# A change to a kernel

A Trainium2 kernel in Tile for eight cores. Each change is traced through the code before it is run; then its result is given, and at the end why.

## The inputs

From the reference program:

~~~python
kernel_name = 'mk_prb_d1_jaxref_r8_09409d'
~~~

The reference program's inputs, by name, type and shape, before any split over the cores:

~~~text
L0_attn_x: bfloat16 [32, 256, 128]
L0_attn_Wq: bfloat16 [128, 128]
L0_attn_bq: bfloat16 [128]
L0_attn_Wk: bfloat16 [128, 128]
L0_attn_bk: bfloat16 [128]
L0_attn_Wv: bfloat16 [128, 128]
L0_attn_bv: bfloat16 [128]
L0_attn_Wo: bfloat16 [128, 128]
L0_attn_bo: bfloat16 [128]
L0_ffn_w_router: bfloat16 [128, 8]
L0_ffn_w1: bfloat16 [8, 128, 256]
L0_ffn_w3: bfloat16 [8, 128, 256]
L0_ffn_w2: bfloat16 [8, 256, 128]
L0_ffn_sw1: bfloat16 [128, 256]
L0_ffn_sw3: bfloat16 [128, 256]
L0_ffn_sw2: bfloat16 [256, 128]
~~~

## The kernel

This version passes the check below.

~~~python
import concourse.bass as bass
import concourse.tile as tile
from concourse import mybir
from concourse.libnrt import logical_to_physical_core_id, PhysicalAddress
from concourse.replica_groups import get_dma_mask_from_physical
from contextlib import ExitStack
BF = mybir.dt.bfloat16
F32 = mybir.dt.float32
ALU = mybir.AluOpType
ACT = mybir.ActivationFunctionType
AX = mybir.AxisListType
ET = mybir.EngineType
CH = [(0, 512), (512, 256), (768, 128), (896, 128)]
def input_shard_spec():
    return {"L0_attn_x": (("core_a", "core_b", "hbm"), None, None)}
def kernel(tc, ins, outs):
    nc = tc.nc
    ins = {k: (v if isinstance(v, bass.AP) else v[:]) for k, v in ins.items()}
    x = ins["L0_attn_x"]
    out = outs[0] if isinstance(outs[0], bass.AP) else outs[0][:]
    NT = 8
    with ExitStack() as ctx:
        ctx.enter_context(nc.allow_low_precision("bf16 data"))
        ctx.enter_context(nc.allow_non_contiguous_dma("weight layouts"))
        cp = ctx.enter_context(tc.sbuf_pool(name="const", bufs=1))
        wk = ctx.enter_context(tc.sbuf_pool(name="work", bufs=3))
        psb = ctx.enter_context(tc.psum_pool(name="psb", bufs=3))
        psm = ctx.enter_context(tc.psum_pool(name="psm", bufs=1))
        dr = ctx.enter_context(tc.tile_pool(name="dr", bufs=1, space=bass.MemoryType.DRAM))
        xs = cp.tile([128, NT, 128], BF, name="xs")
        xv = x.rearrange("b (i p) d -> p (b i) d", p=128)
        wnat = [cp.tile([128, 128], BF, name=f"wnat{j}") for j in range(4)]
        wr = cp.tile([128, 8], BF, name="wr")
        brow = cp.tile([1, 4, 128], BF, name="brow")
        w1 = cp.tile([128, 9, 256], BF, name="w1")
        w3 = cp.tile([128, 9, 256], BF, name="w3")
        w2 = cp.tile([128, 9, 2, 128], BF, name="w2")
        xr = [cp.tile([128, n], BF, name=f"xr{c}") for c, (_, n) in enumerate(CH)]
        order = ExitStack()
        order.enter_context(tc.manual_schedule(
            engines={ET.Activation, ET.PE, ET.DVE, ET.Pool, ET.SP}))
        def ldx(c):
            nc.sync.dma_start(out=xs[:, 2 * c:2 * c + 2, :], in_=xv[:, 2 * c:2 * c + 2, :])
        def ldb(j):
            nc.gpsimd.dma_start(out=brow[:, j, :], in_=ins["L0_attn_" + ("bq", "bk", "bv", "bo")[j]].unsqueeze(0))
        ldx(0)
        nc.scalar.dma_start(out=wnat[1][:], in_=ins["L0_attn_Wk"])
        nc.scalar.dma_start(out=wnat[0][:], in_=ins["L0_attn_Wq"])
        nc.scalar.preload_act_table_set("natural_log_exp_and_others")
        ldx(1)
        ldx(2)
        ldx(3)
        nc.sync.dma_start(out=wnat[2][:], in_=ins["L0_attn_Wv"])
        nc.sync.dma_start(out=wr[:], in_=ins["L0_ffn_w_router"])
        nc.sync.dma_start(out=w1[:, 8, :], in_=ins["L0_ffn_sw1"])
        nc.sync.dma_start(out=w3[:, 8, :], in_=ins["L0_ffn_sw3"])
        nc.sync.dma_start(out=wnat[3][:], in_=ins["L0_attn_Wo"])
        nc.sync.dma_start(out=w2[:, 8, :, :], in_=ins["L0_ffn_sw2"].rearrange("(c p) d -> p c d", p=128))
        for e0 in (0, 4):
            nc.sync.dma_start(out=w1[:, e0:e0 + 4, :], in_=ins["L0_ffn_w1"][e0:e0 + 4].rearrange("e d h -> d e h"))
            nc.sync.dma_start(out=w3[:, e0:e0 + 4, :], in_=ins["L0_ffn_w3"][e0:e0 + 4].rearrange("e d h -> d e h"))
            for e in range(e0, e0 + 4):
                nc.sync.dma_start(out=w2[:, e, :, :],
                                  in_=ins["L0_ffn_w2"][e].rearrange("(c p) d -> p c d", p=128))
        for c, (t0, n) in enumerate(CH):
            xc = x.flatten_outer_dims()[t0:t0 + n]
            if n == 128:
                for q in range(2):
                    nc.sync.dma_start(out=xr[c][64 * q:64 * q + 64], in_=xc[q:128:2])
            else:
                nc.sync.dma_start(out=xr[c][:], in_=xc.rearrange("(p q) d -> p (q d)", p=128))
        ident = cp.tile([128, 128], BF, name="ident")
        nc.gpsimd.memset(ident[:], 1.0)
        nc.gpsimd.affine_select(out=ident[:], in_=ident[:], pattern=[[-1, 128]], compare_op=ALU.is_equal,
                                fill=0.0, base=0, channel_multiplier=1)
        nhalf = cp.tile([128, 2], F32, name="nhalf")
        nc.gpsimd.memset(nhalf[:], -0.5)
        hm4 = cp.tile([128, 4, 4], F32, name="hm4")
        nc.gpsimd.memset(hm4[:], 1.0)
        nc.gpsimd.affine_select(out=hm4[:], in_=hm4[:], pattern=[[-8, 4], [-32, 4]], compare_op=ALU.is_ge,
                                fill=0.0, base=0, channel_multiplier=1)
        nc.gpsimd.affine_select(out=hm4[:], in_=hm4[:], pattern=[[8, 4], [32, 4]], compare_op=ALU.is_ge,
                                fill=0.0, base=7, channel_multiplier=-1)
        Pb = [cp.tile([128, 2, 6, 64], BF, name=f"P{k}") for k in range(14)]
        tri = cp.tile([128, 2, 2, 64], BF, name="tri")
        va = cp.tile([128, 4, 5, 16, 9], BF, name="va")
        for j in (1, 0, 2, 3):
            ldb(j)
        nc.gpsimd.memset(tri[:], 1.0)
        for o in (0, 64):
            nc.gpsimd.affine_select(out=tri[o:o + 64], in_=tri[o:o + 64], pattern=[[0, 2], [0, 2], [1, 64]],
                                    compare_op=ALU.is_ge, fill=0.0, base=0, channel_multiplier=-1)
        ones512 = cp.tile([128, 512], BF, name="ones512")
        nc.vector.memset(ones512[:], 1.0)
        epsc = cp.tile([128, 1], F32, name="epsc")
        nc.vector.memset(epsc[:], 1e-5)
        onesr = cp.tile([1, 128], BF, name="onesr")
        nc.vector.memset(onesr[:], 1.0)
        ones128 = cp.tile([128, 128], BF, name="ones128")
        nc.vector.memset(ones128[:], 1.0)
        for P in Pb:
            nc.vector.memset(P[:, :, 0], 0.0)
        nc.vector.memset(va[:].rearrange("p b s h d -> p (b s h) d")[:, :, 8:9], 1.0)
        wT = [cp.tile([128, 128], BF, name=f"wT{j}") for j in range(4)]
        bcol = cp.tile([128, 2], F32, name="bcol")
        bvb = cp.tile([128, 1], BF, name="bvb")
        hm = cp.tile([128, 4], F32, name="hm")
        def tmp(shape, dt, name):
            return psm.tile(shape, dt, tag="tmp", name=name)
        def tmp2(shape, dt, name):
            return psm.tile(shape, dt, tag="pv", name=name)
        def big(shape, dt, name):
            return psb.tile(shape, dt, tag="big", name=name)
        xn = cp.tile([128, NT, 128], BF, name="xn")
        xnT = cp.tile([128, 1024], BF, name="xnT")
        xT = cp.tile([128, 1024], BF, name="xT")
        mv = cp.tile([128, NT, 2], F32, name="mv")
        rstd = cp.tile([128, NT], F32, name="rstd")
        qT = cp.tile([128, 1024], BF, name="qT")
        kT = cp.tile([128, 1024], BF, name="kT")
        kM = cp.tile([128, 4, 1024], BF, name="kM")
        hold = {}
        def st(i):
            if i == 0:
                s_ = [wk.tile([128, 6], F32, name="st") for _ in range(2)]
                for j in range(2):
                    nc.vector.bn_stats(out=s_[j][:], in_=xs[:, j, :])
                for j in range(2):
                    nc.vector.bn_aggr(out=mv[:, j, :], in_=s_[j][:])
                return
            s_ = wk.tile([128, 6], F32, name="st")
            nc.vector.bn_stats(out=s_[:], in_=xs[:, i, :])
            nc.vector.bn_aggr(out=mv[:, i, :], in_=s_[:])
        def rs(b):
            if b == 0:
                lv = wk.tile([128, 2], F32, name="lv", bufs=1)
                nc.scalar.activation(lv[:], mv[:, 0:2, 1], ACT.Ln, bias=epsc[:])
                nc.scalar.activation(rstd[:, 0:2], lv[:], ACT.Exp, scale=-0.5)
                return
            ve = wk.tile([128, 2], F32, name="ve", bufs=4)
            nc.vector.tensor_scalar(out=ve[:], in0=mv[:, 2 * b:2 * b + 2, 1], scalar1=1e-5, scalar2=None, op0=ALU.add)
            nc.gpsimd.tensor_tensor(out=rstd[:, 2 * b:2 * b + 2], in0=ve[:], in1=nhalf[:], op=ALU.pow)
        def xnorm(b):
            for i in (2 * b, 2 * b + 1):
                nc.vector.tensor_scalar(out=xn[:, i, :], in0=xs[:, i, :], scalar1=mv[:, i, 0:1],
                                        scalar2=rstd[:, i:i + 1], op0=ALU.subtract, op1=ALU.mult)
        def T(key, src, i0, n, dst):
            hold[key] = dst
            for k in range(n):
                nc.tensor.transpose(dst[:, 128 * k:128 * k + 128], src[:, i0 + k, :], ident[:])
        def C(key, dst, i0, n):
            nc.vector.tensor_copy(out=dst[:, 128 * i0:128 * (i0 + n)], in_=hold.pop(key))
        def Ca3(t):
            nc.vector.tensor_copy(out=aT[:, 768:1024].rearrange("d (c q p) -> d c q p", c=2, q=2),
                                  in_=t.rearrange("d (c p q) -> d c q p", c=2, q=2))
        def Wt(j):
            if j != 0:
                hold["pw"] = big([128, 3, 128], BF, "pw")
            pw = hold["pw"]
            nc.tensor.transpose(pw[:, j, :], wnat[j][:], ident[:])
            nc.scalar.copy(wT[j][:], pw[:, j, :])
        def pb():
            hold["pb"] = big([128, 2], F32, "pb")
            for j in (1, 0):
                nc.tensor.matmul(hold["pb"][:, j:j + 1], lhsT=brow[:, j, :], rhs=onesr[:, 0:1], start=True, stop=True)
        def Cpb():
            nc.vector.tensor_copy(out=bcol[:], in_=hold["pb"][:])
        def Pkq(b):
            sl = slice(256 * b, 256 * b + 256)
            if b == 0:
                pk = big([128, 256], F32, "pk")[:]
                pq = big([128, 256], F32, "pq")[:]
            else:
                pkq = tmp([128, 2, 256], F32, "pkq")
                pk, pq = pkq[:, 0, :], pkq[:, 1, :]
            hold["kq"] = pk, pq
            nc.tensor.matmul(pk, lhsT=wT[1][:], rhs=xnT[:, sl], start=True, stop=True)
            nc.tensor.matmul(pq, lhsT=wT[0][:], rhs=xnT[:, sl], start=True, stop=True)
        def Ckq(b):
            sl = slice(256 * b, 256 * b + 256)
            pk, pq = hold["kq"]
            for o in (0, 128):
                nc.vector.tensor_scalar(out=kM[:, 0, o:o + 128], in0=pk[:, o:o + 128], scalar1=bcol[:, 1:2],
                                        scalar2=hm[:, 0:1], op0=ALU.add, op1=ALU.mult)
            nc.scalar.activation(qT[:, sl], pq, ACT.Identity, bias=bcol[:, 0:1])
            Ck(b)
        def Ck(b):
            nc.vector.tensor_scalar(out=kT[:, 256 * b:256 * b + 256], in0=hold["kq"][0], scalar1=bcol[:, 1:2],
                                    scalar2=None, op0=ALU.add)
        def Cq(b):
            nc.vector.tensor_scalar(out=qT[:, 256 * b:256 * b + 256], in0=hold["kq"][1], scalar1=bcol[:, 0:1],
                                    scalar2=None, op0=ALU.add)
        def mk(b, a):
            sl = slice(256 * b, 256 * b + 256)
            nc.vector.tensor_scalar(out=kM[:, a, sl], in0=kT[:, sl], scalar1=hm[:, a:a + 1], scalar2=None,
                                    op0=ALU.mult)
        def Pv(b):
            hold["v"] = v = tmp([128, 2, 128], F32, "pvp")
            t0 = 256 * b
            nc.tensor.matmul(v[:, 0, :], lhsT=xnT[:, t0:t0 + 128], rhs=wT[2][:], start=True, stop=True)
            nc.tensor.matmul(v[0:64, 1, :], lhsT=xnT[:, t0 + 192:t0 + 256], rhs=wT[2][:], start=True, stop=True)
            nc.tensor.matmul(v[64:128, 1, :], lhsT=xnT[:, t0 + 128:t0 + 192], rhs=wT[2][:], start=True, stop=True)
        def vh():
            return hold["v"][:].rearrange("p i (h d) -> p i h d", h=16)
        def Cl(b):
            nc.vector.tensor_copy(out=va[0:64, b, 0:4:3, :, 0:8], in_=vh()[0:64])
        def Ch(b):
            nc.vector.tensor_copy(out=va[64:128, b, 1:3, :, 0:8], in_=vh()[64:128])
        def Cn(b):
            nc.vector.tensor_copy(out=va[:, b, 4, :, 0:8], in_=vh()[:, 0])
        def vz(b):
            for rows, zero in ((slice(0, 64), slice(1, 3)), (slice(64, 128), slice(0, 4, 3))):
                nc.gpsimd.memset(va[rows, b, zero].rearrange("p s h d -> p s (h d)"), 0.0)
        cwd = dr.tile([2, 8, 4, 128], BF, name="cwd")
        cwB = cp.tile([128, 8, 1024], BF, name="cwB")
        xe = cp.tile([128, 8, 1024], BF, name="xe")
        B88 = [128, NT, 8]
        lp = cp.tile([128, NT + 1, 8], F32, name="lp")
        lg = cp.tile(B88, F32, name="lg")
        top = cp.tile(B88, F32, name="top")
        cw = cp.tile(B88, F32, name="cw")
        ge = cp.tile(B88, F32, name="ge")
        cs = cp.tile([128, NT], F32, name="cs")
        cwb = cp.tile([128, 2, 8, 4], BF, name="cwb")
        cwT = cp.tile([64, 128], BF, name="cwT")
        def pr():
            p_ = hold["pr"] = tmp([128, NT + 1, 8], F32, "pr")
            for i in range(NT):
                nc.tensor.matmul(p_[:, i, :], lhsT=xT[:, 128 * i:128 * i + 128], rhs=wr[:], start=True, stop=True)
            nc.tensor.matmul(p_[:, NT, :], lhsT=ones128[:], rhs=wr[:], start=True, stop=True)
        def rda():
            nc.vector.tensor_copy(out=lp[:], in_=hold["pr"][:])
            nc.vector.tensor_tensor(out=lg[:], in0=mv[:, :, 0:1].to_broadcast(B88),
                                    in1=lp[:, NT:NT + 1, :].to_broadcast(B88), op=ALU.mult)
            nc.vector.tensor_tensor(out=lg[:], in0=lp[:, 0:NT, :], in1=lg[:], op=ALU.subtract)
        def rdb():
            for k in range(NT):
                nc.vector.max(out=top[:, k, :], in_=lg[:, k, :])
        def rdc():
            nc.vector.tensor_tensor(out=cw[:], in0=lg[:], in1=top[:, :, 0:1].to_broadcast(B88), op=ALU.subtract)
            nc.vector.tensor_tensor(out=ge[:], in0=lg[:], in1=top[:, :, 1:2].to_broadcast(B88), op=ALU.is_ge)
            nc.vector.tensor_tensor(out=cw[:], in0=cw[:], in1=rstd[:].unsqueeze(2).to_broadcast(B88), op=ALU.mult)
        def rx():
            nc.scalar.activation(cw[:], cw[:], ACT.Exp)
        def r1():
            nc.vector.tensor_tensor(out=cw[:], in0=cw[:], in1=ge[:], op=ALU.mult)
            nc.vector.tensor_reduce(out=cs[:], in_=cw[:], axis=AX.X, op=ALU.add)
            nc.vector.reciprocal(out=cs[:], in_=cs[:])
            nc.vector.tensor_tensor(out=cwb[:].rearrange("p c e i -> p c i e"),
                                    in0=cw[:].rearrange("p (c i) e -> p c i e", c=2),
                                    in1=cs[:].rearrange("p (c i) -> p c i", c=2).unsqueeze(3)
                                    .to_broadcast([128, 2, 4, 8]), op=ALU.mult)
        def pc():
            hold["pc"] = tmp([64, 128], BF, "pc")
            nc.tensor.transpose(hold["pc"][:], cwb[:].rearrange("p c e i -> p (c e i)"), ident[:])
        def Cpc():
            nc.vector.tensor_copy(out=cwT[:], in_=hold.pop("pc")[:])
            nc.sync.dma_start(out=cwd[:].rearrange("c e i p -> (c e i) p"), in_=cwT[:])
            for c, e0, e1 in ((0, 0, 3), (0, 3, 8), (1, 0, 8)):
                nc.sync.dma_start(out=cwB[:, e0:e1, 512 * c:512 * c + 512],
                                  in_=cwd[c, e0:e1].rearrange("e i p -> e (i p)").unsqueeze(0)
                                  .to_broadcast([128, e1 - e0, 512]))
        def mkxe(c, e, eng):
            sl = slice(512 * c, 512 * c + 512)
            eng.tensor_tensor(out=xe[:, e, sl], in0=xnT[:, sl], in1=cwB[:, e, sl], op=ALU.mult)
        at = cp.tile([128, NT, 128], BF, name="at")
        aT = cp.tile([128, 1024], BF, name="aT")
        recs = cp.tile([128, 4, 2, 16], F32, name="recs")
        Ps, pvs = {}, {}
        def warm():
            if "warm" not in hold:
                hold["warm"] = tmp2([128, 128], F32, "warm")
            nc.tensor.matmul(hold["warm"][:], lhsT=ones128[:], rhs=ones512[:, 0:128], start=True, stop=True)
        def fill():
            for _ in range(4):
                nc.tensor.matmul(spare[1], lhsT=ones128[:], rhs=ones512[:, 0:96], start=True, stop=True)
        def S(p):
            ps = [big([128, 2, 512], F32, "ps") for _ in range(2)]
            b, a = p // 4, p % 4
            lo, hi = slice(0, 64), slice(64, 128)
            m = ((lo, slice(64, 320), slice(0, 64), slice(0, 256)), (hi, slice(64, 192), slice(128, 192), slice(128, 256)),
                 (hi, slice(192, 320), slice(64, 128), slice(128, 256)), (lo, slice(0, 64), slice(192, 256), slice(192, 256)),
                 (hi, slice(0, 64), slice(64, 128), slice(64, 128)))
            for ss, ms in (((0, 1), (0, 1)), ((2, 3), (0, 1)), ((0, 1, 2, 3), (2,)), ((0, 1, 2, 3), (3, 4))):
                for j in ms:
                    rows, cols, kr, qr = m[j]
                    for s in ss:
                        r = slice(32 * s, 32 * s + 32)
                        nc.tensor.matmul(ps[s // 2][rows, s % 2, cols], lhsT=kM[r, a, 256 * b:256 * b + 256][:, kr],
                                         rhs=qT[r, 256 * b:256 * b + 256][:, qr], start=True, stop=True)
            for sp in range(2):
                u = 2 * p + sp
                P = Pb[u % len(Pb)]
                nc.scalar.activation(P[:, :, 1:6].rearrange("p j c q -> p j (c q)"), ps[sp][:, :, 0:320], ACT.Exp,
                                     scale=8 ** -0.5)
        def M(u, eng):
            dg = Pb[u % len(Pb)][:, :, 1:3]
            eng.tensor_tensor(out=dg, in0=dg, in1=tri[:], op=ALU.mult)
        spare = {}
        def mkpv(b):
            t = psm.tile([128, 512], F32, tag="pv", name="pv")
            pvs[b] = t[:, 0:288].rearrange("p (i h d) -> p i h d", i=2, h=16)
            spare[0] = t[:, 288:416].bitcast(BF)
            spare[1] = t[:, 416:512]
        def PV(p):
            b, a = p // 4, p % 4
            if b not in pvs:
                mkpv(b)
            pv = pvs[b]
            for sp in range(2):
                P = Pb[(2 * p + sp) % len(Pb)]
                for j in range(2):
                    h = 4 * (2 * sp + j) + a
                    v = va[:, b, :, h, :]
                    Pj = P[:, j].rearrange("p c q -> p (c q)")
                    nc.tensor.matmul(pv[:, :, h, :], lhsT=Pj[:, 128:256], rhs=v[:, 0:3:2], start=True, stop=False)
                    nc.tensor.matmul(pv[:, :, h, :], lhsT=Pj[:, 0:128], rhs=v[:, 1:4:2], start=False, stop=False)
                    nc.tensor.matmul(pv[:, 1, h, :], lhsT=Pj[:, 256:384], rhs=v[:, 4], start=False, stop=True)
        def N(b):
            pv = pvs[b]
            rec = recs[:, b]
            nc.vector.reciprocal(out=rec, in_=pv[:, :, :, 8])
            nc.vector.tensor_tensor(out=at[:, 2 * b:2 * b + 2, :].rearrange("p i (h d) -> p i h d", h=16),
                                    in0=pv[:, :, :, 0:8], in1=rec.unsqueeze(3).to_broadcast([128, 2, 16, 8]),
                                    op=ALU.mult)
        okc = cp.tile([128, 32], F32, name="okc")
        okb = cp.tile([128, 1], BF, name="okb")
        ecol = cp.tile([128, 384], F32, name="ecol")
        flag = cp.tile([1, 1], mybir.dt.int32, name="flag")
        def ck(b):
            rf = recs[:, b].rearrange("p i h -> p (i h)")
            if b == 0:
                nc.vector.memset(okc[:], 1.0)
            nc.vector.scalar_tensor_tensor(out=okc[:], in0=rf, scalar=1e-30, in1=okc[:], op0=ALU.is_ge, op1=ALU.mult)
            nc.vector.scalar_tensor_tensor(out=okc[:], in0=rf, scalar=1e25, in1=okc[:], op0=ALU.is_le, op1=ALU.mult)
        def ok():
            nc.vector.tensor_reduce(out=okb[:], in_=okc[:], axis=AX.X, op=ALU.min)
        def check2():
            pf = tmp2([1, 1], F32, "pf")
            nc.tensor.matmul(pf[:], lhsT=okb[:], rhs=ones128[:, 0:1], start=True, stop=True)
            nc.vector.tensor_scalar(out=flag[:], in0=pf[:], scalar1=127.5, scalar2=None, op0=ALU.is_lt)
        def exact():
            rv = nc.values_load(flag[0:1, 0:1], min_val=0, max_val=1)
            with tc.If(rv > 0):
                hm16 = wk.tile([128, 16], F32, name="hm16", bufs=1)
                nc.gpsimd.memset(hm16[:], 1.0)
                nc.gpsimd.affine_select(out=hm16[:], in_=hm16[:], pattern=[[-8, 16]], compare_op=ALU.is_ge,
                                        fill=0.0, base=0, channel_multiplier=1)
                nc.gpsimd.affine_select(out=hm16[:], in_=hm16[:], pattern=[[8, 16]], compare_op=ALU.is_ge,
                                        fill=0.0, base=7, channel_multiplier=-1)
                nc.gpsimd.memset(ecol[:], 2.718281828459045)
                with tc.For_i(0, 64, 1) as i:
                    b, h = i // 16, i % 16
                    kst = wk.tile([128, 256], BF, name="kst", bufs=1)
                    qst = wk.tile([128, 256], BF, name="qst", bufs=1)
                    vst = wk.tile([128, 2, 9], BF, name="vst", bufs=1)
                    nc.vector.tensor_scalar(out=kst[:], in0=kT[:, bass.ds(b * 256, 256)],
                                            scalar1=hm16[:, bass.ds(h, 1)], scalar2=None, op0=ALU.mult)
                    nc.vector.tensor_copy(out=qst[:], in_=qT[:, bass.ds(b * 256, 256)])
                    for j, r, sl_ in ((0, slice(0, 128), 4), (1, slice(0, 64), 3), (1, slice(64, 128), 2)):
                        nc.vector.tensor_copy(out=vst[r, j], in_=va[r, bass.ds(b, 1), sl_, bass.ds(h, 1), :]
                                              .rearrange("p b h d -> p (b h d)"))
                    sc = tmp2([128, 512], F32, "sc")
                    nc.tensor.matmul(sc[:, 0:128], lhsT=qst[:, 0:128], rhs=kst[:, 0:128], start=True, stop=True)
                    nc.tensor.matmul(sc[:, 128:384], lhsT=qst[:, 128:256], rhs=kst[:], start=True, stop=True)
                    ss = wk.tile([128, 384], F32, name="ss", bufs=1)
                    nc.vector.tensor_scalar(out=ss[:], in0=sc[:, 0:384], scalar1=8 ** -0.5, scalar2=None, op0=ALU.mult)
                    for o in (0, 256):
                        nc.gpsimd.affine_select(out=ss[:, o:o + 128], in_=ss[:, o:o + 128], pattern=[[-1, 128]],
                                                compare_op=ALU.is_ge, fill=-1e30, base=0, channel_multiplier=1)
                    mx = wk.tile([128, 2], F32, name="mx", bufs=1)
                    P = wk.tile([128, 384], BF, name="Px", bufs=1)
                    for j, (o, w) in enumerate(((0, 128), (128, 256))):
                        nc.vector.tensor_reduce(out=mx[:, j:j + 1], in_=ss[:, o:o + w], axis=AX.X, op=ALU.max)
                        nc.vector.tensor_scalar(out=ss[:, o:o + w], in0=ss[:, o:o + w], scalar1=mx[:, j:j + 1],
                                                scalar2=-100.0, op0=ALU.subtract, op1=ALU.max)
                    nc.gpsimd.tensor_tensor(out=P[:], in0=ecol[:], in1=ss[:], op=ALU.pow)
                    pT = tmp2([128, 384], BF, "pT")
                    PT = wk.tile([128, 384], BF, name="PT", bufs=1)
                    Pw = wk.tile([128, 128], BF, name="Pw", bufs=1)
                    nc.vector.tensor_copy(out=Pw[:, 0:64], in_=P[:, 320:384])
                    nc.vector.tensor_copy(out=Pw[:, 64:128], in_=P[:, 256:320])
                    for o, P_ in ((0, P[:, 0:128]), (128, P[:, 128:256]), (256, Pw[:])):
                        nc.tensor.transpose(pT[:, o:o + 128], P_, ident[:])
                    nc.vector.tensor_copy(out=PT[:], in_=pT[:])
                    o2 = tmp2([128, 2, 9], F32, "o2")
                    nc.tensor.matmul(o2[:, 0], lhsT=PT[:, 0:128], rhs=vst[:, 0], start=True, stop=True)
                    nc.tensor.matmul(o2[:, 1], lhsT=PT[:, 128:256], rhs=vst[:, 0], start=True, stop=False)
                    nc.tensor.matmul(o2[:, 1], lhsT=PT[:, 256:384], rhs=vst[:, 1], start=False, stop=True)
                    rx = wk.tile([128, 2], F32, name="rx", bufs=1)
                    nc.vector.reciprocal(out=rx[:], in_=o2[:, :, 8])
                    ax = wk.tile([128, 2, 8], BF, name="ax", bufs=1)
                    nc.vector.tensor_tensor(out=ax[:], in0=o2[:, :, 0:8],
                                            in1=rx[:].unsqueeze(2).to_broadcast([128, 2, 8]), op=ALU.mult)
                    nc.vector.tensor_copy(out=at[:, bass.ds(b * 2, 2), bass.ds(h * 8, 8)], in_=ax[:])
                pt = tmp2([128, 1024], BF, "pt")[:]
                T("x", at, 0, 8, pt)
                nc.vector.tensor_copy(out=aT[:, 0:768], in_=pt[:, 0:768])
                Ca3(pt[:, 768:1024])
        pieces = []
        for c, (_, n) in enumerate(CH):
            items = [(e, hh) for e in (8, 0, 1, 2, 3, 4, 5, 6, 7) for hh in range(2)]
            w = 512 // n
            pieces += [(c, items[j:j + w]) for j in range(0, len(items), w)]
        py, gs = {}, {}
        brow2 = cp.tile([1, 128], BF, name="brow2")
        def H(k):
            c, items = pieces[k]
            t0, n = CH[c]
            sl = slice(t0, t0 + n)
            def cols(t):
                return t[:, sl].rearrange("k (p q) -> k q p", q=2) if n == 128 else t[:, sl]
            w = n * len(items)
            ph = big([128, 2, 512], F32, "ph")
            for i, (e, hh) in enumerate(items):
                nc.tensor.matmul(ph[:, 0, n * i:n * i + n], lhsT=w1[:, e, 128 * hh:128 * hh + 128], rhs=cols(xnT),
                                 start=True, stop=True)
            for i, (e, hh) in enumerate(items):
                src3 = cols(xnT) if e == 8 else cols(xe[:, e])
                nc.tensor.matmul(ph[:, 1, n * i:n * i + n], lhsT=w3[:, e, 128 * hh:128 * hh + 128], rhs=src3,
                                 start=True, stop=True)
            g = wk.tile([128, 512], BF, name="g", bufs=8)
            gs[k] = g
            sg = wk.tile([128, 512], BF, name="sg", bufs=4)
            nc.scalar.activation(sg[:, 0:w], ph[:, 0, 0:w], ACT.Silu)
            nc.vector.tensor_tensor(out=g[:, 0:w], in0=sg[:, 0:w], in1=ph[:, 1, 0:w], op=ALU.mult)
        mine = [cp.tile([128, n], BF, name=f"mine{c}") for c, (_, n) in enumerate(CH)]
        def Y(k):
            c, items = pieces[k]
            t0, n = CH[c]
            m = n // 128
            if items[0] == (8, 0):
                py[c] = psm.tile([128, m, 128], F32, tag="pv" if c % 2 else "tmp", name="py")
                nc.tensor.matmul(py[c][:], lhsT=onesr[:], rhs=brow2[:].unsqueeze(1).to_broadcast([1, m, 128]),
                                 start=True, stop=False)
            g = gs.pop(k)
            last = items[-1] == (7, 1)
            if last:
                for q in range(m):
                    nc.tensor.matmul(py[c][:, q, :], lhsT=aT[:, t0 + q:t0 + n:m], rhs=wT[3][:],
                                     start=False, stop=False)
            for i, (e, hh) in enumerate(items):
                for q in range(m):
                    nc.tensor.matmul(py[c][:, q, :], lhsT=g[:, n * i + q:n * i + n:m], rhs=w2[:, e, hh, :],
                                     start=False, stop=(e, hh) == (7, 1) and q == m - 1)
            if last:
                nc.vector.tensor_tensor(out=mine[c][:], in0=xr[c][:],
                                        in1=py[c][:].rearrange("p q d -> p (q d)"), op=ALU.add)
                send(c)
        rows = [64 if n == 128 else 128 for _, n in CH]
        every = [cp.tile([r, 8, 128 * n // r], BF, name=f"every{c}") for c, ((_, n), r) in enumerate(zip(CH, rows))]
        outr = out.flatten_outer_dims().rearrange("(r t) d -> r t d", r=8)
        ov = [outr[:, t0:t0 + n].rearrange("r (p q) d -> p r (q d)", p=r) for (t0, n), r in zip(CH, rows)]
        cc = ctx.enter_context(tc.collective(replica_groups=[list(range(8))],
                                             shared_outs=[e[:] for e in every], sems=len(CH)))
        def send(c):
            recv = cc.sems[c]
            if CH[c][1] == 128:
                for q in range(2):
                    (nc.scalar if c == len(CH) - 1 else nc.sync).dma_start(
                        out=ov[c][:, 0, 128 * q:128 * q + 128], in_=mine[c][64 * q:64 * q + 64])
            else:
                nc.sync.dma_start(out=ov[c][:, 0], in_=mine[c][:])
            for arm in tc.SwitchCoreId([ET.Pool, ET.SP]):
                rank = arm.logical % 8
                if rank == 0:
                    cc.wait_entry_barrier(synchronizes=[every[c][:]])
                    cc.wait_inc(recv, 7 * 4, acquire=[every[c][:]])
                    nc.sync.dma_start(out=ov[c][:, 1:8], in_=every[c][:, 1:8])
                else:
                    root = logical_to_physical_core_id(arm.logical - rank, arm.node_id_4, trn_type="TRN2")
                    mask = get_dma_mask_from_physical(arm.pa.phys, root)
                    engines = [e for e in range(16) if mask >> e & 1]
                    pa = PhysicalAddress.from_phys(root)
                    parts = [(every[c][:, rank], mine[c][:])]
                    if CH[c][1] == 128:
                        parts = [(every[c][:, rank, 128 * q:128 * q + 128], mine[c][64 * q:64 * q + 64])
                                 for q in range(2)]
                    w = 4 // len(parts)
                    for q, (dst, src) in enumerate(parts):
                        use = sum(1 << engines[(4 * rank + w * q + k) % len(engines)] for k in range(w))
                        cc.remote_dma(dst, src, remote_sem=recv, pid=pa.pnc, routing_id=pa.rid, dma_engine_mask=use)
        def bv():
            hold["bv"] = tmp([128, 1], F32, "pbv")
            nc.tensor.matmul(hold["bv"][:], lhsT=brow[:, 2, :], rhs=onesr[:, 0:1], start=True, stop=True)
        def Cbv():
            nc.vector.tensor_copy(out=bvb[:], in_=hold.pop("bv")[:])
        def bo():
            hold["bo"] = tmp([1, 128], F32, "pbo")
            nc.tensor.matmul(hold["bo"][:], lhsT=onesr[:, 0:1], rhs=brow[:, 3, :], start=True, stop=False)
            nc.tensor.matmul(hold["bo"][:], lhsT=bvb[:], rhs=wT[3][:], start=False, stop=True)
        def Cbo():
            nc.vector.tensor_copy(out=brow2[:], in_=hold.pop("bo")[:])
        wnat3 = wnat[3][:].unsqueeze(1)
        Wt(1)
        nc.vector.tensor_reduce(out=hm[:], in_=hm4[:], axis=AX.X, op=ALU.max)
        warm()
        warm()
        warm()
        T("xT", xs, 0, 4, tmp([128, 512], BF, "pt")[:])
        warm()
        warm()
        warm()
        warm()
        warm()
        st(0)
        rs(0)
        st(2)
        Wt(0)
        warm()
        pb()
        warm()
        st(3)
        C("xT", xT, 0, 4)
        xnorm(0)
        rs(1)
        Cpb()
        warm()
        warm()
        T("x0", xn, 0, 2, tmp([128, 256], BF, "pt")[:])
        warm()
        warm()
        warm()
        warm()
        Wt(2)
        st(4)
        warm()
        warm()
        vz(1)
        C("x0", xnT, 0, 2)
        st(5)
        Pkq(0)
        warm()
        xnorm(1)
        warm()
        Pv(0)
        warm()
        warm()
        warm()
        Ckq(0)
        vz(0)
        Cl(0)
        Cn(0)
        mkpv(0)
        T("x1", xn, 2, 2, spare[0])
        S(0)
        Ch(0)
        mk(0, 1)
        rs(2)
        fill()
        st(6)
        T("xT", xs, 4, 4, tmp([128, 512], BF, "pt")[:])
        C("x1", xnT, 2, 2)
        S(1)
        M(0, nc.gpsimd)
        fill()
        C("xT", xT, 4, 4)
        M(1, nc.gpsimd)
        mk(0, 2)
        M(3, nc.gpsimd)
        Pkq(1)
        S(2)
        st(7)
        xnorm(2)
        fill()
        T("x2", xn, 4, 2, spare[0])
        fill()
        mk(0, 3)
        S(3)
        Cq(1)
        rs(3)
        Ck(1)
        pr()
        C("x2", xnT, 4, 2)
        mk(1, 0)
        mk(1, 3)
        mk(1, 1)
        PV(0)
        S(4)
        rda()
        Pkq(2)
        M(2, nc.gpsimd)
        xnorm(3)
        PV(1)
        Ck(2)
        S(5)
        Cq(2)
        fill()
        mk(1, 2)
        M(4, nc.gpsimd)
        fill()
        fill()
        Pv(1)
        M(5, nc.gpsimd)
        M(7, nc.gpsimd)
        rdb()
        Cl(1)
        M(8, nc.gpsimd)
        M(6, nc.gpsimd)
        S(6)
        rdc()
        Ch(1)
        M(11, nc.gpsimd)
        PV(2)
        rx()
        T("x3", xn, 6, 2, spare[0])
        M(10, nc.gpsimd)
        Cn(1)
        mk(2, 0)
        fill()
        fill()
        M(12, nc.gpsimd)
        fill()
        C("x3", xnT, 6, 2)
        mk(2, 1)
        S(7)
        bv()
        fill()
        PV(3)
        S(8)
        Cbv()
        M(9, nc.gpsimd)
        r1()
        M(14, nc.gpsimd)
        Pkq(3)
        N(0)
        S(9)
        PV(4)
        Ck(3)
        Cq(3)
        PV(5)
        M(13, nc.gpsimd)
        mk(2, 2)
        M(15, nc.vector)
        pc()
        T("a0", at, 0, 2, spare[0])
        S(10)
        vz(2)
        mk(3, 1)
        Cpc()
        M(17, nc.gpsimd)
        fill()
        mk(3, 2)
        Pv(3)
        PV(6)
        M(18, nc.gpsimd)
        mk(2, 3)
        Ch(3)
        Cl(3)
        Cn(3)
        S(11)
        fill()
        mk(3, 0)
        PV(7)
        mk(3, 3)
        Pv(2)
        S(12)
        C("a0", aT, 0, 2)
        M(20, nc.gpsimd)
        N(1)
        S(13)
        M(16, nc.gpsimd)
        Ch(2)
        Cl(2)
        fill()
        Cn(2)
        fill()
        PV(8)
        M(19, nc.vector)
        M(24, nc.gpsimd)
        T("w3", wnat3, 0, 1, tmp([128, 128], BF, "pt")[:])
        S(14)
        M(23, nc.vector)
        ck(0)
        nc.vector.tensor_copy(out=wT[3][:], in_=hold.pop("w3"))
        M(26, nc.vector)
        ck(1)
        M(21, nc.gpsimd)
        PV(9)
        M(28, nc.gpsimd)
        M(25, nc.gpsimd)
        bo()
        M(22, nc.vector)
        Cbo()
        fill()
        M(29, nc.vector)
        S(15)
        mkxe(0, 2, nc.vector)
        PV(10)
        PV(11)
        T("a1", at, 2, 2, spare[0])
        M(27, nc.gpsimd)
        N(2)
        vz(3)
        C("a1", aT, 2, 2)
        mkxe(0, 5, nc.gpsimd)
        mkxe(0, 1, nc.vector)
        mkxe(0, 0, nc.vector)
        H(0)
        H(1)
        M(30, nc.gpsimd)
        PV(12)
        H(2)
        ck(2)
        PV(13)
        PV(14)
        H(3)
        T("a2", at, 4, 2, spare[0])
        H(4)
        C("a2", aT, 4, 2)
        Y(0)
        H(5)
        mkxe(0, 4, nc.gpsimd)
        Y(1)
        Y(2)
        H(6)
        M(31, nc.gpsimd)
        H(7)
        mkxe(0, 3, nc.gpsimd)
        mkxe(0, 7, nc.gpsimd)
        PV(15)
        N(3)
        H(8)
        Y(3)
        mkxe(0, 6, nc.gpsimd)
        for e in range(8):
            mkxe(1, e, nc.gpsimd)
        H(9)
        Y(4)
        H(10)
        T("a3", at, 6, 2, spare[0])
        ck(3)
        Y(5)
        Ca3(hold.pop("a3"))
        Y(6)
        ok()
        H(11)
        Y(7)
        Y(8)
        H(12)
        check2()
        H(13)
        Y(9)
        H(14)
        exact()
        Y(10)
        H(15)
        H(16)
        H(17)
        Y(11)
        Y(12)
        Y(13)
        Y(14)
        n = len(pieces)
        for k in range(18, n):
            H(k)
            Y(k - 3)
        for k in range(n - 3, n):
            Y(k)
        order.close()
~~~

## The check

Each version is built for the chip and then run in the instruction-level simulator with its race detector on. The run must end, and the outputs must be finite and agree with the reference within bounds. A version can fail by a data race, a semaphore race, a deadlock, NaN or inf, wrong values, a read of memory that it has not written, or a refusal by the build. The simulator fills memory that was never written with NaN and refuses most reads of bytes that still belong to an earlier tile. Tile gives a tile its slot at its first write; tiles of one tag take their slots in the order in which the code first writes them, while other ready work may be reordered; a deadlock over slots is found when the kernel is built. The race detector takes semaphore waits and drains, with what follows from them, as order. Queue order serves between TensorE's matmuls and transposes, except in the row-tile case below; on another engine it does not order a compute instruction's write after an earlier compute instruction's read, whatever the distance. It also counts as data races, when nothing orders them, two engines on one PSUM bank and 32-partition quadrant, reads included; two matmuls from different row tiles of one tiling mode into one bank and quadrant; and two Pool instructions in which different Q7 cores both read or both write the same 16 partitions, the cores being counted from each operand's start partition. A wait on an engine's compute instruction covers its earlier compute instructions. Most reads of SBUF or PSUM bytes last written under another tensor's name are refused, padding included.

## Change 1, to the kernel above

~~~diff
--- before.py
+++ after.py
@@ -94,10 +94,7 @@
         nc.vector.memset(ones512[:], 1.0)
         epsc = cp.tile([128, 1], F32, name="epsc")
         nc.vector.memset(epsc[:], 1e-5)
-        onesr = cp.tile([1, 128], BF, name="onesr")
-        nc.vector.memset(onesr[:], 1.0)
-        ones128 = cp.tile([128, 128], BF, name="ones128")
-        nc.vector.memset(ones128[:], 1.0)
+        onesr, ones128 = ones512[0:1, 0:128], ones512[:, 0:128]
         for P in Pb:
             nc.vector.memset(P[:, :, 0], 0.0)
         nc.vector.memset(va[:].rearrange("p b s h d -> p (b s h) d")[:, :, 8:9], 1.0)
@@ -492,259 +489,259 @@
         def Cbo():
             nc.vector.tensor_copy(out=brow2[:], in_=hold.pop("bo")[:])
         wnat3 = wnat[3][:].unsqueeze(1)
+        vz(2)
+        st(0)
         Wt(1)
+        warm()
+        warm()
+        T("xT", xs, 0, 4, tmp([128, 512], BF, "pt")[:])
+        warm()
+        warm()
+        rs(0)
+        warm()
+        st(2)
+        vz(3)
+        warm()
+        st(3)
+        warm()
+        Wt(0)
+        vz(1)
+        warm()
+        C("xT", xT, 0, 4)
+        warm()
+        warm()
+        xnorm(0)
+        warm()
+        Wt(2)
+        warm()
+        T("x0", xn, 0, 2, tmp([128, 256], BF, "pt")[:])
+        warm()
+        pb()
+        warm()
         nc.vector.tensor_reduce(out=hm[:], in_=hm4[:], axis=AX.X, op=ALU.max)
-        warm()
-        warm()
-        warm()
-        T("xT", xs, 0, 4, tmp([128, 512], BF, "pt")[:])
-        warm()
-        warm()
-        warm()
-        warm()
-        warm()
-        st(0)
-        rs(0)
-        st(2)
-        Wt(0)
-        warm()
-        pb()
-        warm()
-        st(3)
-        C("xT", xT, 0, 4)
-        xnorm(0)
+        st(4)
+        warm()
+        warm()
+        C("x0", xnT, 0, 2)
+        warm()
+        Pkq(0)
+        warm()
+        warm()
+        st(5)
+        Cpb()
+        warm()
+        warm()
         rs(1)
-        Cpb()
-        warm()
-        warm()
-        T("x0", xn, 0, 2, tmp([128, 256], BF, "pt")[:])
-        warm()
-        warm()
-        warm()
-        warm()
-        Wt(2)
-        st(4)
-        warm()
-        warm()
-        vz(1)
-        C("x0", xnT, 0, 2)
-        st(5)
-        Pkq(0)
+        rs(2)
+        Ckq(0)
         warm()
         xnorm(1)
-        warm()
-        Pv(0)
-        warm()
-        warm()
-        warm()
-        Ckq(0)
+        T("xT", xs, 4, 4, tmp([128, 512], BF, "pt")[:])
         vz(0)
-        Cl(0)
-        Cn(0)
+        C("xT", xT, 4, 4)
+        mk(0, 1)
+        mk(0, 2)
+        st(6)
+        S(0)
+        warm()
         mkpv(0)
         T("x1", xn, 2, 2, spare[0])
-        S(0)
+        Pv(0)
+        S(1)
+        C("x1", xnT, 2, 2)
+        fill()
+        M(0, nc.gpsimd)
+        fill()
+        M(2, nc.gpsimd)
+        S(2)
+        Cn(0)
+        M(1, nc.gpsimd)
+        fill()
         Ch(0)
-        mk(0, 1)
-        rs(2)
-        fill()
-        st(6)
-        T("xT", xs, 4, 4, tmp([128, 512], BF, "pt")[:])
-        C("x1", xnT, 2, 2)
-        S(1)
-        M(0, nc.gpsimd)
-        fill()
-        C("xT", xT, 4, 4)
-        M(1, nc.gpsimd)
-        mk(0, 2)
+        Cl(0)
+        mk(0, 3)
+        fill()
+        xnorm(2)
+        Pkq(1)
+        st(7)
+        S(3)
+        Ck(1)
+        rs(3)
+        T("x2", xn, 4, 2, spare[0])
+        M(5, nc.gpsimd)
+        Cq(1)
+        PV(0)
+        mk(1, 0)
+        mk(1, 1)
+        pr()
+        S(4)
         M(3, nc.gpsimd)
-        Pkq(1)
-        S(2)
-        st(7)
-        xnorm(2)
-        fill()
-        T("x2", xn, 4, 2, spare[0])
-        fill()
-        mk(0, 3)
-        S(3)
-        Cq(1)
-        rs(3)
-        Ck(1)
-        pr()
         C("x2", xnT, 4, 2)
-        mk(1, 0)
-        mk(1, 3)
-        mk(1, 1)
-        PV(0)
-        S(4)
+        fill()
+        fill()
+        mk(1, 2)
         rda()
+        rdb()
         Pkq(2)
-        M(2, nc.gpsimd)
-        xnorm(3)
-        PV(1)
         Ck(2)
+        M(4, nc.gpsimd)
+        M(7, nc.gpsimd)
+        rdc()
         S(5)
         Cq(2)
         fill()
-        mk(1, 2)
-        M(4, nc.gpsimd)
+        PV(1)
+        mk(1, 3)
+        PV(2)
+        xnorm(3)
+        M(8, nc.gpsimd)
+        rx()
+        mk(2, 1)
+        S(6)
+        fill()
+        M(6, nc.gpsimd)
         fill()
         fill()
         Pv(1)
-        M(5, nc.gpsimd)
-        M(7, nc.gpsimd)
-        rdb()
+        S(7)
+        M(9, nc.gpsimd)
+        M(12, nc.gpsimd)
+        T("x3", xn, 6, 2, spare[0])
+        fill()
+        mk(2, 3)
+        PV(3)
         Cl(1)
-        M(8, nc.gpsimd)
-        M(6, nc.gpsimd)
-        S(6)
-        rdc()
+        fill()
+        mk(2, 0)
+        Cn(1)
+        S(8)
         Ch(1)
+        C("x3", xnT, 6, 2)
+        N(0)
+        Pkq(3)
+        S(9)
+        M(14, nc.vector)
+        mk(2, 2)
+        M(10, nc.gpsimd)
+        PV(4)
         M(11, nc.gpsimd)
-        PV(2)
-        rx()
-        T("x3", xn, 6, 2, spare[0])
-        M(10, nc.gpsimd)
-        Cn(1)
-        mk(2, 0)
-        fill()
-        fill()
-        M(12, nc.gpsimd)
-        fill()
-        C("x3", xnT, 6, 2)
-        mk(2, 1)
-        S(7)
-        bv()
-        fill()
-        PV(3)
-        S(8)
-        Cbv()
-        M(9, nc.gpsimd)
         r1()
-        M(14, nc.gpsimd)
-        Pkq(3)
-        N(0)
-        S(9)
-        PV(4)
+        fill()
+        PV(5)
+        S(10)
+        M(13, nc.gpsimd)
         Ck(3)
+        fill()
+        T("a0", at, 0, 2, spare[0])
         Cq(3)
-        PV(5)
-        M(13, nc.gpsimd)
-        mk(2, 2)
-        M(15, nc.vector)
+        mk(3, 3)
+        fill()
+        M(15, nc.gpsimd)
+        fill()
+        M(17, nc.gpsimd)
         pc()
-        T("a0", at, 0, 2, spare[0])
-        S(10)
-        vz(2)
+        mk(3, 0)
+        Cpc()
+        S(11)
+        mk(3, 2)
+        PV(6)
+        M(18, nc.vector)
         mk(3, 1)
-        Cpc()
-        M(17, nc.gpsimd)
-        fill()
-        mk(3, 2)
-        Pv(3)
-        PV(6)
-        M(18, nc.gpsimd)
-        mk(2, 3)
-        Ch(3)
-        Cl(3)
-        Cn(3)
-        S(11)
-        fill()
-        mk(3, 0)
-        PV(7)
-        mk(3, 3)
         Pv(2)
         S(12)
         C("a0", aT, 0, 2)
+        M(16, nc.gpsimd)
+        PV(7)
+        Ch(2)
+        Cn(2)
+        S(13)
+        Cl(2)
+        T("w3", wnat3, 0, 1, tmp([128, 128], BF, "pt")[:])
+        N(1)
+        nc.vector.tensor_copy(out=wT[3][:], in_=hold.pop("w3"))
+        M(19, nc.vector)
+        M(23, nc.gpsimd)
+        M(21, nc.vector)
+        PV(8)
+        M(24, nc.vector)
+        bv()
+        S(14)
+        T("a1", at, 2, 2, spare[0])
+        PV(9)
+        ck(0)
+        Cbv()
+        ck(1)
+        Pv(3)
+        C("a1", aT, 2, 2)
         M(20, nc.gpsimd)
-        N(1)
-        S(13)
-        M(16, nc.gpsimd)
-        Ch(2)
-        Cl(2)
-        fill()
-        Cn(2)
-        fill()
-        PV(8)
-        M(19, nc.vector)
-        M(24, nc.gpsimd)
-        T("w3", wnat3, 0, 1, tmp([128, 128], BF, "pt")[:])
-        S(14)
-        M(23, nc.vector)
-        ck(0)
-        nc.vector.tensor_copy(out=wT[3][:], in_=hold.pop("w3"))
-        M(26, nc.vector)
-        ck(1)
-        M(21, nc.gpsimd)
-        PV(9)
-        M(28, nc.gpsimd)
-        M(25, nc.gpsimd)
-        bo()
-        M(22, nc.vector)
-        Cbo()
-        fill()
-        M(29, nc.vector)
+        M(22, nc.gpsimd)
+        Cl(3)
         S(15)
+        Ch(3)
+        M(27, nc.gpsimd)
+        Cn(3)
+        PV(10)
+        M(25, nc.vector)
+        PV(11)
+        N(2)
         mkxe(0, 2, nc.vector)
-        PV(10)
-        PV(11)
-        T("a1", at, 2, 2, spare[0])
-        M(27, nc.gpsimd)
-        N(2)
-        vz(3)
-        C("a1", aT, 2, 2)
-        mkxe(0, 5, nc.gpsimd)
+        M(26, nc.gpsimd)
+        M(28, nc.vector)
+        mkxe(0, 0, nc.vector)
+        M(29, nc.gpsimd)
         mkxe(0, 1, nc.vector)
-        mkxe(0, 0, nc.vector)
+        ck(2)
         H(0)
+        M(31, nc.gpsimd)
         H(1)
-        M(30, nc.gpsimd)
         PV(12)
         H(2)
-        ck(2)
         PV(13)
-        PV(14)
+        bo()
+        mkxe(0, 5, nc.gpsimd)
+        Cbo()
         H(3)
         T("a2", at, 4, 2, spare[0])
+        M(30, nc.gpsimd)
         H(4)
+        PV(14)
+        mkxe(0, 3, nc.gpsimd)
+        H(5)
+        Y(0)
+        PV(15)
         C("a2", aT, 4, 2)
-        Y(0)
-        H(5)
+        mkxe(0, 6, nc.gpsimd)
+        H(6)
+        H(7)
+        N(3)
+        Y(1)
+        H(8)
         mkxe(0, 4, nc.gpsimd)
-        Y(1)
         Y(2)
-        H(6)
-        M(31, nc.gpsimd)
-        H(7)
-        mkxe(0, 3, nc.gpsimd)
+        H(9)
+        Y(3)
+        H(10)
+        Y(4)
+        T("a3", at, 6, 2, spare[0])
+        ck(3)
         mkxe(0, 7, nc.gpsimd)
-        PV(15)
-        N(3)
-        H(8)
-        Y(3)
-        mkxe(0, 6, nc.gpsimd)
         for e in range(8):
             mkxe(1, e, nc.gpsimd)
-        H(9)
-        Y(4)
-        H(10)
-        T("a3", at, 6, 2, spare[0])
-        ck(3)
+        Ca3(hold.pop("a3"))
+        ok()
         Y(5)
-        Ca3(hold.pop("a3"))
+        H(11)
         Y(6)
-        ok()
-        H(11)
-        Y(7)
-        Y(8)
         H(12)
         check2()
         H(13)
-        Y(9)
+        Y(7)
+        Y(8)
         H(14)
         exact()
+        Y(9)
+        H(15)
         Y(10)
-        H(15)
         H(16)
         H(17)
         Y(11)
~~~

### Trace

1. Diff, in order.
 - Setup: tiles `onesr` and `ones128` and their two DVE memsets go. Both names become views of `ones512`: `[0:1, 0:128]` and `[:, 0:128]`.
 - Schedule body: the calls from `Wt(1)` to `H(17)` are reordered. Touched are the PSUM tags `tmp` (1 slot), `pv` (1), `big` (3), the 14 `Pb` buffers, `va`, `kM`, `qT`, `xnT`, `cwB`, `xe`, `aT`, the `g` ring (8) and some engine choices for `M`. DMAs and `send` stay as they are.

2. Views. `nc.vector.memset(ones512[:], 1.0)` stands directly above and writes all 128 x 512 bf16 values. Readers: `onesr[:, 0:1]` in `pb`, `bv`, `bo`; `onesr[:]` in `Y`; `ones128[:]` in `warm`, `fill`, `pr`; `ones128[:, 0:1]` in `check2`. Shapes stay [1,128] and [128,128], dtype BF, start partition 0, so each K=1 matmul keeps its row tile. Indexing an access pattern again is already done by `qT[r, ...][:, qr]`. In `warm`, lhsT and rhs now cover the same bytes, but both are reads. Legal, and written before use under the name `ones512`.

3. Tag `tmp`, one bank: does any tile's last reader come after the next tile's first write? New order of writer, then readers:
 - `T("xT",0)` / `C`; `T("x0")` / `C`; `T("xT",4)` / `C`;
 - `Pv(0)` / `Cn(0)`, `Ch(0)`, `Cl(0)`; `Pkq(1)` / `Ck(1)`, `Cq(1)`; `pr` / `rda`;
 - `Pkq(2)` / `Ck(2)`, `Cq(2)`; `Pv(1)` / `Cl`, `Cn`, `Ch`; `Pkq(3)` / `Ck(3)`, `Cq(3)`; `pc` / `Cpc`;
 - `Pv(2)` / `Ch`, `Cn`, `Cl`; `T("w3")` / copy to `wT[3]`; `bv` / `Cbv`; `Pv(3)` / `Cl`, `Ch`, `Cn`; `bo` / `Cbo`; `Y(0)` opens `py[0]`.
 Every reader precedes the next writer. `py[0]` lives to `Y(17)`, and no `tmp(` call follows `Y(0)`. No cycle. The `hold` keys `v`, `kq` and `xT` are likewise read before they are replaced.

4. Tag `pv`. The last `warm()` is the line before `mkpv(0)`; all later filler uses `spare[1]`.
 - Tile 0: `T x1`, `C x1`, `T x2`, `C x2`, `T x3`, `C x3`, `N(0)`, all before `PV(4)`.
 - Tile 1: `T a0`, `C a0`, `N(1)` before `PV(8)`.
 - Tile 2: `T a1` now sits after `PV(8)`; `N(1)` has filled `at` by then. `C a1` and `N(2)` precede `PV(12)`.
 - Tile 3: `T a2`, `C a2`, `N(3)`, `T a3`, `Ca3`, all before `check2` writes `pf`.
 Then `exact`, then `py[1]` at `Y(18)`. No accessor is late.

5. Does a transpose or `fill` inside the pv bank damage an open sum? The Trainium skill's PSUM page says a 2-byte transpose clears the bank's written-bits. `PV` opens and ends each head's three matmuls within one call, and TensorE matmuls complete in program order. `fill` and `T` fall only between calls, so no group is open. Columns 0:288, 288:416 and 416:512 are disjoint, so x2, still unread during `PV(0)`, survives. Engine against engine on that bank is within one tile, where Tile serializes same-bank pairs.

6. Tag `big`. First writes: pw (`Wt(1)`, shared by `Wt(0)`), pw (`Wt(2)`), pb, pk, pq, then two per `S`, then one per `H`. `Wt(0)` still runs while `hold["pw"]` is the tile of `Wt(1)`. pk takes the first pw's slot after its two ACT copies; pq takes the second. `Cpb` now follows `Pkq(0)`, but pb holds the third slot, which pk and pq do not need. `Cpb` and `Ckq(0)` both precede `S(0)`. Closed.

7. Front data. `st(0)` precedes `rs(0)`, then `xnorm(0)`; `st(2)`, `st(3)` precede `rs(1)`; `st(4)`, `st(5)` precede `rs(2)`; `st(6)`, `st(7)` precede `rs(3)`; each `xnorm(b)` follows `rs(b)`. `hm` is reduced later, yet before its first reader `Ckq(0)`. `bcol` comes from `Cpb` before that too.

8. `S` inputs. S(1), S(2), S(3) follow mk(0,1), mk(0,2), mk(0,3). S(4) follows mk(1,0) and Cq(1); S(5) to S(7) follow mk(1,1), mk(1,2), mk(1,3). S(8) follows mk(2,0) and Cq(2); S(9) to S(11) follow mk(2,1), mk(2,2), mk(2,3). mk(3,0) to mk(3,3) and Cq(3) all precede S(12). Each mk follows its Ck.

9. Does the 14-buffer `Pb` ring lose data? S(p) overwrites what PV(p-7) reads. PV(0) before S(7), PV(1) before S(8), PV(2) before S(9), PV(3) before S(10), PV(4) before S(11), PV(5) before S(12), PV(6) before S(13), PV(7) before S(14), PV(8) before S(15): all hold.
 Masks: M(0), M(1) precede PV(0); M(2), M(3) precede PV(1); M(16), M(17) precede PV(8); M(20), M(21) precede PV(10); M(22), M(23) precede PV(11); M(26), M(27) precede PV(13); M(30), M(31) precede PV(15). The remaining pairs check the same way, each M after its S. Indices 0 to 31 occur once each.

10. `va`. All `vz` follow the DVE memset of the ones column, and they zero only the unused half-slots. `Cl` writes slots 0 and 3 of rows 0:64, `vz` slots 1 and 2 there; the upper half is the reverse. So moving vz(2) and vz(3) early erases nothing. All of block b's writers precede PV(4b).

11. Pool cores. `vz` on rows 64:128 starts at partition 64, so core 0 serves 64-79 there, while in a 128-row instruction core 4 does. New neighbours are vz(1) then rs(1), and vz(0) then M(0). No printed semaphore orders them; Tile generates the waits, and how it treats this pair is not visible here. The same kind of pair, `tri[64:128]` then rs(1), was already present, so the move introduces no new kind. A small doubt remains.

12. Routing and tail. `pr` follows both xT copies; `rda` follows st(7); `rdc` follows rs(3); `rx`, `r1`, `pc`, `Cpc` run in order. For chunk 0, H(2e+2) needs mkxe(0,e): e=3 is before H(5) (needed at H(8)), e=4 before H(9) (needed at H(10)), e=6 before H(6), e=7 after `ck(3)` (needed at H(16)). All eight occur.
 `bvb` and `wT[3]` precede `bo`; `brow2` precedes Y(0). The g ring: H(k) needs Y(k-8). H(8) has Y(0), H(12) has Y(4), H(14) has Y(6), H(17) has Y(9). aT is first read at Y(17), after `Ca3` and `exact`. `ck(0)` to `ck(3)` each follow their `N`.

13. Weighing. Every slot wait points to earlier code, so code order itself satisfies all waits, and no value is read before its writer. The riskiest new access is `T("a1")` in the bank of open block 2, closed by `N(1)` before `PV(8)` and by `C("a1")` before `PV(12)`. The Pool core pairs are the residual risk. Forecast: this version should pass.

Verdict before the run: it passes the check (chance of passing: 90 in 100).

### Result

The version passed the check.

## Why change 1 passed

A near version read memory that it had not written, or went out of bounds:

~~~text
concourse.bass_interp.WorkerFailure: Worker process crashed during simulation: 1 (exit code 1), 2 (exit code 1), 3 (exit code 1), 4 (exit code 1), 5 (exit code 1), 6 (exit code 1), 7 (exit code 1), 8 (exit code 1)
Worker 1 raised RuntimeError: Attempt to read data for sbuf tensor mv_220 (id: 53) accessed memory that's partially uninitialized
(The other workers' errors are in this exception's `raised`, and on stderr.)
~~~

From that version to this one (the hunks that bear on the fault; one other is left out):

~~~diff
--- before.py
+++ after.py
@@ -493,259 +490,259 @@
             nc.vector.tensor_copy(out=brow2[:], in_=hold.pop("bo")[:])
         wnat3 = wnat[3][:].unsqueeze(1)
+        vz(2)
+        st(0)
+        Wt(1)
+        warm()
+        warm()
+        T("xT", xs, 0, 4, tmp([128, 512], BF, "pt")[:])
+        warm()
+        warm()
+        rs(0)
+        warm()
+        st(2)
+        vz(3)
+        warm()
+        st(3)
+        warm()
+        Wt(0)
+        vz(1)
+        warm()
+        C("xT", xT, 0, 4)
+        warm()
+        warm()
+        xnorm(0)
+        warm()
+        Wt(2)
+        warm()
+        T("x0", xn, 0, 2, tmp([128, 256], BF, "pt")[:])
+        warm()
+        pb()
+        warm()
         nc.vector.tensor_reduce(out=hm[:], in_=hm4[:], axis=AX.X, op=ALU.max)
-        Wt(1)
-        warm()
-        warm()
-        T("xT", xs, 0, 4, tmp([128, 512], BF, "pt")[:])
-        warm()
-        warm()
-        st(0)
-        rs(0)
-        warm()
-        warm()
-        Wt(0)
-        warm()
-        warm()
-        warm()
-        warm()
-        st(2)
-        warm()
-        st(3)
-        C("xT", xT, 0, 4)
-        warm()
-        xnorm(0)
+        st(4)
+        warm()
+        warm()
+        C("x0", xnT, 0, 2)
+        warm()
+        Pkq(0)
+        warm()
+        warm()
+        st(5)
+        Cpb()
+        warm()
+        warm()
         rs(1)
-        warm()
-        T("x0", xn, 0, 2, tmp([128, 256], BF, "pt")[:])
-        warm()
-        pb()
-        warm()
-        warm()
-        Wt(2)
-        st(4)
-        warm()
-        warm()
-        C("x0", xnT, 0, 2)
-        st(5)
+        rs(2)
+        Ckq(0)
+        warm()
+        xnorm(1)
         T("xT", xs, 4, 4, tmp([128, 512], BF, "pt")[:])
-        Cpb()
-        xnorm(1)
-        warm()
-        Pkq(0)
-        rs(2)
-        vz(1)
+        vz(0)
         C("xT", xT, 4, 4)
-        warm()
-        warm()
-        Ckq(0)
-        warm()
-        warm()
-        pr()
+        mk(0, 1)
+        mk(0, 2)
+        st(6)
+        S(0)
+        warm()
         mkpv(0)
         T("x1", xn, 2, 2, spare[0])
-        S(0)
-        rda()
-        mk(0, 1)
-        xnorm(2)
         Pv(0)
         S(1)
+        C("x1", xnT, 2, 2)
+        fill()
         M(0, nc.gpsimd)
-        C("x1", xnT, 2, 2)
+        fill()
+        M(2, nc.gpsimd)
+        S(2)
+        Cn(0)
+        M(1, nc.gpsimd)
+        fill()
+        Ch(0)
         Cl(0)
+        mk(0, 3)
+        fill()
+        xnorm(2)
+        Pkq(1)
+        st(7)
+        S(3)
+        Ck(1)
+        rs(3)
         T("x2", xn, 4, 2, spare[0])
-        Ch(0)
-        fill()
-        Cn(0)
-        mk(0, 2)
-        fill()
-        st(6)
-        fill()
-        T("w3", wnat3, 0, 1, tmp([128, 128], BF, "pt")[:])
-        nc.vector.tensor_copy(out=wT[3][:], in_=hold.pop("w3"))
-        S(2)
-        fill()
-        st(7)
-        M(2, nc.gpsimd)
-        Pkq(1)
-        mk(0, 3)
-        S(3)
+        M(5, nc.gpsimd)
+        Cq(1)
+        PV(0)
+        mk(1, 0)
+        mk(1, 1)
+        pr()
+        S(4)
+        M(3, nc.gpsimd)
         C("x2", xnT, 4, 2)
         fill()
         fill()
-        Ck(1)
-        vz(0)
-        M(1, nc.gpsimd)
-        M(3, nc.gpsimd)
-        Cq(1)
-        fill()
-        mk(1, 0)
+        mk(1, 2)
+        rda()
+        rdb()
+        Pkq(2)
+        Ck(2)
+        M(4, nc.gpsimd)
+        M(7, nc.gpsimd)
+        rdc()
+        S(5)
+        Cq(2)
+        fill()
+        PV(1)
         mk(1, 3)
-        S(4)
-        M(5, nc.gpsimd)
-        Pkq(2)
-        rs(3)
-        PV(0)
-        mk(1, 2)
-        mk(1, 1)
-        rdb()
-        rdc()
+        PV(2)
         xnorm(3)
-        Ck(2)
-        Cq(2)
-        S(5)
-        M(4, nc.gpsimd)
-        PV(1)
-        mk(2, 2)
-        fill()
-        PV(2)
-        mk(2, 0)
+        M(8, nc.gpsimd)
         rx()
         mk(2, 1)
         S(6)
-        r1()
         fill()
         M(6, nc.gpsimd)
         fill()
-        M(8, nc.gpsimd)
-        M(7, nc.gpsimd)
+        fill()
+        Pv(1)
+        S(7)
+        M(9, nc.gpsimd)
+        M(12, nc.gpsimd)
         T("x3", xn, 6, 2, spare[0])
-        vz(3)
-        Pv(1)
+        fill()
+        mk(2, 3)
+        PV(3)
+        Cl(1)
+        fill()
+        mk(2, 0)
         Cn(1)
-        Cl(1)
-        S(7)
-        fill()
-        M(9, nc.gpsimd)
-        M(11, nc.gpsimd)
-        fill()
-        PV(3)
+        S(8)
         Ch(1)
-        S(8)
         C("x3", xnT, 6, 2)
-        M(10, nc.gpsimd)
         N(0)
         Pkq(3)
+        S(9)
+        M(14, nc.vector)
+        mk(2, 2)
+        M(10, nc.gpsimd)
+        PV(4)
+        M(11, nc.gpsimd)
+        r1()
+        fill()
+        PV(5)
+        S(10)
+        M(13, nc.gpsimd)
+        Ck(3)
+        fill()
+        T("a0", at, 0, 2, spare[0])
         Cq(3)
-        vz(2)
-        S(9)
-        Ck(3)
-        M(12, nc.gpsimd)
-        M(13, nc.vector)
-        PV(4)
-        mk(2, 3)
-        PV(5)
+        mk(3, 3)
+        fill()
+        M(15, nc.gpsimd)
+        fill()
+        M(17, nc.gpsimd)
         pc()
-        mk(3, 3)
-        M(18, nc.gpsimd)
+        mk(3, 0)
         Cpc()
-        M(14, nc.gpsimd)
-        S(10)
-        fill()
+        S(11)
+        mk(3, 2)
         PV(6)
-        M(15, nc.vector)
+        M(18, nc.vector)
+        mk(3, 1)
         Pv(2)
-        S(11)
+        S(12)
+        C("a0", aT, 0, 2)
+        M(16, nc.gpsimd)
+        PV(7)
+        Ch(2)
+        Cn(2)
+        S(13)
+        Cl(2)
+        T("w3", wnat3, 0, 1, tmp([128, 128], BF, "pt")[:])
+        N(1)
+        nc.vector.tensor_copy(out=wT[3][:], in_=hold.pop("w3"))
+        M(19, nc.vector)
+        M(23, nc.gpsimd)
+        M(21, nc.vector)
+        PV(8)
+        M(24, nc.vector)
+        bv()
+        S(14)
+        T("a1", at, 2, 2, spare[0])
+        PV(9)
         ck(0)
-        mk(3, 0)
-        Cl(2)
-        mk(3, 1)
-        fill()
-        fill()
+        Cbv()
+        ck(1)
+        Pv(3)
+        C("a1", aT, 2, 2)
+        M(20, nc.gpsimd)
         M(22, nc.gpsimd)
-        Cn(2)
-        M(17, nc.gpsimd)
-        M(19, nc.vector)
-        M(20, nc.gpsimd)
-        Ch(2)
-        M(16, nc.vector)
-        PV(7)
-        T("a0", at, 0, 2, spare[0])
-        N(1)
-        S(12)
-        Pv(3)
-        S(13)
-        C("a0", aT, 0, 2)
-        M(23, nc.gpsimd)
-        mk(3, 2)
+        Cl(3)
+        S(15)
+        Ch(3)
+        M(27, nc.gpsimd)
+        Cn(3)
+        PV(10)
+        M(25, nc.vector)
+        PV(11)
+        N(2)
+        mkxe(0, 2, nc.vector)
         M(26, nc.gpsimd)
-        M(21, nc.vector)
-        M(25, nc.vector)
-        PV(8)
-        Ch(3)
-        Cl(3)
-        PV(9)
-        S(14)
-        PV(10)
-        ck(1)
-        Cn(3)
-        PV(11)
-        M(24, nc.gpsimd)
-        S(15)
-        fill()
-        bv()
+        M(28, nc.vector)
+        mkxe(0, 0, nc.vector)
         M(29, nc.gpsimd)
-        mkxe(0, 2, nc.vector)
-        Cbv()
-        T("a1", at, 2, 2, spare[0])
-        M(28, nc.gpsimd)
         mkxe(0, 1, nc.vector)
-        N(2)
-        C("a1", aT, 2, 2)
         ck(2)
-        mkxe(0, 0, nc.vector)
-        M(27, nc.vector)
         H(0)
+        M(31, nc.gpsimd)
         H(1)
         PV(12)
-        bo()
         H(2)
         PV(13)
+        bo()
+        mkxe(0, 5, nc.gpsimd)
+        Cbo()
+        H(3)
+        T("a2", at, 4, 2, spare[0])
+        M(30, nc.gpsimd)
+        H(4)
         PV(14)
-        Cbo()
-        T("a2", at, 4, 2, spare[0])
-        C("a2", aT, 4, 2)
-        H(3)
-        H(4)
+        mkxe(0, 3, nc.gpsimd)
         H(5)
         Y(0)
-        Y(1)
-        mkxe(0, 7, nc.gpsimd)
-        M(30, nc.gpsimd)
-        M(31, nc.gpsimd)
         PV(15)
-        N(3)
+        C("a2", aT, 4, 2)
+        mkxe(0, 6, nc.gpsimd)
         H(6)
         H(7)
-        mkxe(0, 3, nc.gpsimd)
+        N(3)
+        Y(1)
         H(8)
-        mkxe(0, 6, nc.gpsimd)
+        mkxe(0, 4, nc.gpsimd)
+        Y(2)
+        H(9)
+        Y(3)
+        H(10)
+        Y(4)
+        T("a3", at, 6, 2, spare[0])
         ck(3)
-        Y(2)
-        T("a3", at, 6, 2, spare[0])
-        Ca3(hold.pop("a3"))
-        mkxe(0, 4, nc.gpsimd)
-        Y(3)
-        H(9)
-        ok()
-        Y(4)
-        mkxe(0, 5, nc.gpsimd)
+        mkxe(0, 7, nc.gpsimd)
         for e in range(8):
             mkxe(1, e, nc.gpsimd)
-        H(10)
+        Ca3(hold.pop("a3"))
+        ok()
+        Y(5)
         H(11)
-        Y(5)
         Y(6)
         H(12)
         check2()
+        H(13)
         Y(7)
-        H(13)
+        Y(8)
         H(14)
         exact()
-        Y(8)
+        Y(9)
         H(15)
-        Y(9)
+        Y(10)
         H(16)
         H(17)
-        Y(10)
         Y(11)
         Y(12)
~~~

The place where the near version broke is the router step. `rda` reads `mv[:, :, 0:1].to_broadcast(B88)`, the means of all eight token tiles. Each `st(i)` fills a single tile of `mv`, apart from `st(0)`, which fills tiles 0 and 1. So `rda` must come after every `st`, unlike `rs(b)` and `xnorm(b)`, which need two tiles each. In this version `st(6)` stands before `S(0)`, `st(7)` before `S(3)`, and `rda()` only after `pr()` and `S(4)`, so all of `mv` is written.

The near version put `pr()` and `rda()` early: `rda()` stood right after `S(0)`, while `st(6)` came after `mk(0, 2)` and `st(7)` after `S(2)`. Tiles 6 and 7 of `mv` were unwritten then. The message, "sbuf tensor mv_220 ... partially uninitialized", names that buffer. The instruction is not named, but the near version's `rs` and `xnorm` calls all follow the statistics that they read, which leaves `rda`. The rule, that most reads of unwritten memory are refused, this one among them, comes from the message and the stated check.

The new views are safe as well: `nc.vector.memset(ones512[:], 1.0)` fills every byte that `onesr` and `ones128` name, before any reader.

The trace in hindsight. Step 12 decided the point that the near version failed: "`rda` follows st(7)". Step 7 adds that each `rs(b)` and `xnorm(b)` follows its statistics. The recounts agree: mask indices 0 to 31 once each, the 14-buffer ring up to PV(8) before S(15), and the `g` ring up to H(17) after Y(9). Step 11's list of new neighbours leaves out `rs(2)` then `vz(0)`, a pair of the same kind. The step rested on Tile's unseen waits for Pool instructions that start at different partitions; the pass settles that doubt for the simulator and its race detector on this order, and says nothing about the chip.

To carry over. When a hand-ordered schedule is rearranged, check a reader of a whole buffer, such as `rda` on `mv`, against the last of the calls that fill it piece by piece, and not only against the per-block readers.
